# A change to a kernel

A Trainium2 kernel in raw Bass. Each change is traced through the code before it is run; then its result is given, and at the end why.

## The inputs

The reference program's inputs, by name, type and shape:

~~~text
L0_attn_x: float32 [4, 1024, 256]
L0_attn_mask: bool [512, 512]
L0_attn_Wq: float32 [256, 256]
L0_attn_Wk: float32 [256, 256]
L0_attn_Wv: float32 [256, 256]
L0_attn_Wout: float32 [256, 256]
L0_ffn_gate_w: float32 [10, 256]
L0_ffn_gate_b: float32 [10]
L0_ffn_expert_w: float32 [8, 256, 256]
L0_ffn_expert_b: float32 [8, 256]
L1_attn_Wq: float32 [256, 256]
L1_attn_Wk: float32 [16, 256]
L1_attn_Wv: float32 [16, 256]
L1_ffn_w_freq_real: float32 [256, 256]
L1_ffn_w_freq_imag: float32 [256, 256]
L1_ffn_bias: float32 [256]
~~~

## The kernel

This version passes the check below. Parts that the changes do not touch are left out, as marked.

~~~python
from contextlib import ExitStack
import numpy as np
import concourse.bass as bass
from concourse import mybir
F32 = mybir.dt.float32
BF16 = mybir.dt.bfloat16
U32 = mybir.dt.uint32
F32R = mybir.dt.float32r
ALU = mybir.AluOpType
ACT = mybir.ActivationFunctionType
AX = mybir.AxisListType
P = 128
B, S, D, H = 4, 1024, 256, 16
DH = D // H
KC = D // P
TILES = B * S // P
CHUNK = 4
CHUNKS = TILES // CHUNK
CT = CHUNK * P
HG = 4
GROUPS = B * H // HG
GF = HG * DH
HALVES = 2 * GROUPS
HQ = S // 2
KT = S // P
QT = HQ // P
PARTS = 2
Q_PARTS = (0, 0, 1)
K_PARTS = (0, 1, 0)
ROWS = len(Q_PARTS) * DH
ROW_TILE = 64
HPS = HG // 2
VW = 32
BLOCK = 32
EXPERTS, NULLS = 8, 2
GATES = EXPERTS + NULLS
EPS = 1e-5
SCALE = DH ** -0.5
SCRATCH = 9216
def ge(engine, semaphore, value):
    if isinstance(value, int) and value <= 0:
        return
    engine.wait_ge(semaphore, value)
def ge_bare(engine, semaphore, value):
    if not isinstance(value, int):
        engine.lower_val(value)
        engine.wait_ge(semaphore, 1)
    ge(engine, semaphore, value)
class Chain:
    def __init__(self, engine, semaphore):
        self.engine, self.semaphore, self.base, self.count = engine, semaphore, 0, 0
    def then(self, instruction, bare=False):
        instruction.then_inc(self.semaphore, 1)
        self.count += 1
        (ge_bare if bare else ge)(self.engine, self.semaphore, self.base + self.count)
def chunk_loop(engine, body, first, last=CHUNKS - 1, chain=None, per_chunk=0):
    lead, loops = 1, (CHUNKS - 4) // 2
    for c in range(first, lead):
        body(0, c)
    before = chain.count if chain else 0
    with engine.Fori(0, loops) as J:
        if chain:
            chain.base, chain.count = J * (2 * per_chunk), before
        body(J, lead)
        body(J, lead + 1)
        assert not chain or chain.count == before + 2 * per_chunk, (chain.count, before)
    if chain:
        chain.base = (loops - 1) * 2 * per_chunk
    for c in range(lead + 2 * loops, last + 1):
        body(0, c)
def on(J, u, by=0):
    return not isinstance(J, int) or 0 <= u + by < CHUNKS
class Memory:
    def __init__(self, nc, ctx):
        def sb(name, shape, dt=F32):
            return ctx.enter_context(nc.sbuf_tensor(name, shape, dt))
        self.x = sb("x_res", [P, TILES, D])
        self.z = sb("z_res", [P, GROUPS, KT, GF])
        self.v = sb("v_res", [P, GROUPS, KT, GF])
        self.mean = sb("mean_first", [P, TILES])
        self.rstd = sb("rstd_first", [P, TILES])
# ... lines 82 to 84 left out
        self.scratch = sb("scratch", [P, SCRATCH])
        self.ident = sb("ident", [P, P])
        self.wout = sb("wout", [P, KC, D])
        self.wq1 = sb("wq1", [P, KC, D])
        self.wk1 = sb("wk1", [P, KC, DH])
        self.wv1 = sb("wv1", [P, KC, DH])
        self.gate_w = sb("gate_w_sb", [P, KC, GATES])
# ... lines 92 to 104 stand in the diff
class Loads:
    def __init__(self, nc, ctx):
        def sem(name):
            return ctx.enter_context(nc.semaphore(name))
        self.x_first = [sem("x_loaded0"), sem("x_loaded1")]
        self.x_rest = sem("x_loaded_rest")
        self.projection, self.dft, self.rest = sem("proj_w_loaded"), sem("dft_loaded"), sem("rest_loaded")
# ... lines 112 to 118 left out
def setup(nc, m, io, loads, ones_dram):
    with ExitStack() as ctx:
# ... lines 121 to 129 left out
        def _(act):
            act.dma_start(m.ident[:, :], io["ident"]).then_inc(loads.projection, 16)
            for dst, name in ((m.wq0, "wq0"), (m.wk0, "wk0"), (m.wv0, "wv0")):
                act.dma_start(dst[:, :, :], chunked(io[name])).then_inc(loads.projection, 16)
            loads.n_projection = 16 * 4
        @block.vector
        def _(dve):
# ... lines 137 to 143 stand in the diff
        @block.gpsimd
        def _(pool):
            pool.memset(m.k_stack[96:128, :, :, :].bitcast(F32), 1.0)
def load_x(sp, m, io, c, semaphore):
# ... lines 148 to 154 stand in the diff
    experts = io["expert_w"].rearrange("e (c p) n -> p c e n", p=P)
    rest += [(m.expert_w[:, c, :, :], experts[:, c, :, :]) for c in range(KC)]
    for dst, src in rest:
        sp.dma_start(dst, src).then_inc(loads.rest, 16)
        loads.n_rest += 16
def load_filter(sp, m, io, loads):
    for dst, name in zip(dft_views(m), ("dft_cos", "dft_sin", "dft_minus_cos", "w_real", "w_imag")):
        sp.dma_start(dst, chunked(io[name])).then_inc(loads.dft, 16)
class Stacks:
    EARLY_HALVES = 2
    def __init__(self, nc, ctx, m, layer, q_dram, k_dram):
        self.m, self.shared, self.q_dram, self.k_dram = m, layer == 1, q_dram, k_dram
        self.q_loaded = [ctx.enter_context(nc.semaphore(f"q_loaded{i}_{layer}")) for i in range(4)]
        self.k_loaded = [ctx.enter_context(nc.semaphore(f"k_loaded{i}_{layer}")) for i in range(2)]
        self.ones_loaded = ctx.enter_context(nc.semaphore(f"ones_loaded_{layer}"))
        self.stored = [ctx.enter_context(nc.semaphore(f"{name}_stored_{layer}")) for name in "qk"]
# ... lines 171 to 173 left out
    def load_q(self, sp, J, r):
        slot, qh = r % 4, r % 2
        src = self.of_group(self.q_dram, 2 * J + r // 2)[:, :, :, :, qh * HQ:(qh + 1) * HQ]
        for side in range(2):
            for j, part in enumerate(Q_PARTS):
                at = side * ROW_TILE + j * DH
# ... lines 180 to 188 left out
        for side in range(2):
# ... lines 190 to 198 left out
    W = KC * D
    return [flat[:, i * W:(i + 1) * W].rearrange("p (c n) -> p c n", c=KC) for i in (10, 11, 12, 13, 14, 15, 13)]
def projection(nc, m, ctx, layer, stacks, io, loads=None, ones_dram=None):
    shared = layer == 1
# ... lines 203 to 206 left out
    XT_BANK, Q_BANK, K_BANK, V_BANK = 0, 2, 4, 6
    def sem(name):
        return ctx.enter_context(nc.semaphore(f"{name}_{layer}"))
    stats_ready, rstd_ready, xln_ready = sem("stats_ready"), sem("rstd_ready"), sem("xln_ready")
    xt_full, xt_ready = sem("xt_full"), sem("xt_ready")
# ... lines 212 to 214 left out
    low = [sem("q_low"), sem("k_low")]
    stored = stacks.stored
# ... lines 217 to 219 left out
    W = CHUNK * D
    free = m.z[:, :, :, :].rearrange("p g t n -> p (g t n)")
    xln = [free[:, (4 + i) * W:(5 + i) * W].rearrange("p (t d) -> p t d", t=CHUNK) for i in range(2)]
    xt = [cut(i * W, W).rearrange("p (c t) -> p c t", c=KC) for i in range(2)]
    parts = [cut((2 + i * PARTS) * W, W * PARTS).bitcast(F32R).rearrange(
        "p (s c t) -> p s c t", s=PARTS, c=KC) for i in range(2)]
    bn = ctx.enter_context(nc.sbuf_tensor(f"bn_{layer}", [P, CHUNK, 6], F32))
    mv = ctx.enter_context(nc.sbuf_tensor(f"mv_{layer}", [P, 2, CHUNK, 2], F32))
    var = ctx.enter_context(nc.sbuf_tensor(f"var_{layer}", [P, CHUNK], F32))
    rstd = ctx.enter_context(nc.sbuf_tensor(f"rstd_{layer}", [P, 2, CHUNK], F32))
    dve_chain, pool_chain = Chain(nc.vector, dve_steps), Chain(nc.gpsimd, pool_steps)
# ... lines 231 to 271 left out
    def gpsimd(pool, part="rest"):
        def body(J, u):
            if not on(J, u, 2):
                return
            c, nxt = 2 * J + u, u % 2
            pool.wait_ge(stats_ready, c + 3)
            pool_chain.then(pool.tensor_tensor(var[:, :], mv[:, nxt, :, 1], m.eps[:, :], ALU.add))
            pool.tensor_tensor(rstd[:, nxt, :], var[:, :], m.minus_half[:, :], ALU.pow).then_inc(rstd_ready, 1)
        if part != "rest":
            body(0, part)
            return
        chunk_loop(pool, body, EARLY - 2, chain=pool_chain, per_chunk=1)
        if loads:
            pool.memset(m.v_group[:, :, :, :, :], 0.0).then_inc(presets, 1)
            pool.wait_ge(presets, 1)
            pool.memset(m.v_group[:, :, :, :, DH:DH + 1], 1.0).then_inc(presets, 1)
    def vector(dve, part="rest"):
# ... lines 289 to 404 left out
def attention(nc, m, layer, stacks, nxt, max_dram, loads=None, io=None):
    shared = layer == 1
    S_BANK, ST_BANK, ST_BANKS, PV_BANK = 0, 4, 3, 7
    P_SLOTS = 4
    UNITS = HG * QT
    SIDE = UNITS // 2
    MAX_LOADS = 16 * 2 * PARTS
    HEAD_AT = (1, 3, 0, 2)
    with ExitStack() as ctx:
        def sem(name):
            return ctx.enter_context(nc.semaphore(f"{name}_{layer}"))
        q_loaded, k_loaded = stacks.q_loaded, stacks.k_loaded
        v_ready = sem("v_ready")
        item_full, item_done = sem("item_full"), sem("item_done")
        max_loaded = [sem(f"max_loaded{i}") for i in range(2)]
# ... lines 420 to 423 left out
        max_stored = sem("max_stored")
# ... lines 425 to 429 left out
        max_parts = ctx.enter_context(nc.sbuf_tensor(f"max_parts_{layer}", [P, 2, PARTS, BLOCK], F32R))
# ... lines 431 to 435 left out
        def fold_step(pe, k):
            which, j, i, kc = k // 8, k // 4 % 2, k // 2 % 2, k % 2
            pairs = (((w_real, cos), (w_imag, sin)), ((w_real, sin), (w_imag, minus_cos)), ((a_t, cos), (nb_t, sin)))
            left, right = pairs[which][i]
            if k == 0:
                pe.wait_ge(loads.dft, loads.n_dft)
                pe.wait_ge(item_done, starts[HALVES - 1])
# ... lines 443 to 448 left out
        FOLDS, at = {}, 0
        for where, count in zip([(HALVES - 2, s) for s in range(KT // 2, KT)] + [(HALVES - 1, s) for s in range(KT)],
                                (2, 2, 2, 2, 2, 2, 2, 2, 0, 3, 3, 2)):
            FOLDS[where] = range(at, at + count)
            at += count
        def fold_copy(act, i):
            dst, scale = ((a_t, 1.0 / D), (nb_t, 1.0 / D), (m.fold[:, :, :], 1.0))[i]
            act.wait_ge(transforms, i + 1)
            act.activation(dst, m.psum[:, FOLD_BANKS[i], :].rearrange("p (c n) -> p c n", c=KC), ACT.Copy,
                           scale=scale).then_inc(scaled if i < 2 else folded, 1)
        def items(n):
            out = []
            for s in range(KT):
                second = s < KT // 2
                half = n + 1 if second else n + 2
                if 0 <= half < HALVES:
                    out += [(s, "unit", SIDE * side + QT * second + s % QT) for side in range(2)]
                if s == 2 and 0 <= n - 1 < HALVES:
# ... lines 467 to 472 stand in the diff
        for n in range(FIRST, LAST + 1):
            starts[n] = k
            k += len(items(n))
        FULL = len(items(LOOP_FROM))
        def start_of(J, r, per=PER):
            return starts[r] if isinstance(J, int) else J * (per * FULL) + starts[r]
        def loop(engine, period, chain=None, per_period=0, per=PER):
            loops = LOOPS * PER // per
            for n in range(FIRST, LOOP_FROM):
                period(0, n)
            before = chain.count if chain else 0
            with engine.Fori(0, loops) as J:
                if chain:
                    chain.base, chain.count = J * (per * per_period), before
                for r in range(LOOP_FROM, LOOP_FROM + per):
                    period(J, r)
                assert not chain or chain.count == before + per * per_period
            if chain:
                chain.base = (loops - 1) * per * per_period
            for n in range(LOOP_FROM + per * loops, LAST + 1):
                period(0, n)
        def ring(J, r):
            base = start_of(J, r)
            shape = items(r)
            return [(s, kind, unit, base + i, (starts[r] + i) % 2) for i, (s, kind, unit) in enumerate(shape)]
        def out_at(r):
            return [i for i, it in enumerate(items(r)) if it[1] == "out"][0]
        block = ctx.enter_context(nc.Block())
        @block.sync
        def _(sp):
            def period(J, r):
                n = PER * J + r
                static = isinstance(J, int)
# ... lines 506 to 511 stand in the diff
                if not static or stacks.EARLY_HALVES <= n + 3 < HALVES:
                    stacks.load_q(sp, J, r + 3)
# ... lines 514 to 531 stand in the diff
        @block.gpsimd
        def _(pool):
            def v_copy(J, g):
                if shared:
                    b = (2 * J + g) // (GROUPS // B)
                    src = m.v[:, bass.ds(b * (GROUPS // B), 1), :, 0:DH].rearrange("p o t (h d) -> p (o t) h d", h=1)
                    src = src.to_broadcast([P, KT, HG, DH])
                else:
                    src = m.v[:, bass.ds(2 * J + g, 1), :, :].rearrange("p o t (h d) -> p (o t) h d", h=HG)
                pool.tensor_copy(m.v_group[:, g % 2, :, :, 0:DH], src).then_inc(v_ready, 1)
            def period(J, r):
                n = PER * J + r
                static = isinstance(J, int)
                if r % 2 == 0 and (not static or (n >= 2 and n // 2 + 1 < GROUPS)):
                    pool.wait_ge(pv_done, n * KT)
                    v_copy(J, r // 2 + 1)
                if not static or 0 <= n + 1 < HALVES:
                    par = (r + 1) % 2
                    ge(pool, max_loaded[par], MAX_LOADS * (2 * J + (r + 1) // 2))
                    pool.wait_ge(max_turned, n + 2)
                    new = turned[:, par, :]
                    high, low = (max_parts[:, par, i, :] for i in range(PARTS))
                    pool.tensor_tensor(high, new, m.zeros[:, :], ALU.add).then_inc(max_high, 1)
                    pool.wait_ge(max_high, n + 2)
# ... lines 556 to 562 stand in the diff
            def unit_half(J, unit, index, slot, half_r, kh):
                side, pair, t = unit // SIDE, unit // QT % HPS, unit % QT
                if kh == 0:
                    ge(pe, item_done, index - 1)
                if unit == 0 and kh == 0:
# ... lines 568 to 583 left out
            def pv(J, r, s):
                n = PER * J + r
                pe.wait_ge(exp_done, n * (KT * HG) + HG * (s + 1))
                if s == 0:
                    pe.wait_ge(v_ready, n // 2 + 1 if isinstance(J, int) else 2 * J + r // 2 + 1)
# ... lines 589 to 618 left out
            def period(J, r):
                on = 0 <= r < HALVES
                todo = ring(J, r)
                for s in range(KT):
# ... lines 623 to 645 left out
                    if not shared and r == HALVES - 1 and s == 4:
                        assert starts[r] % 2 == 0
                        pe.wait_ge(item_done, starts[r] + 1)
# ... lines 649 to 653 left out
        def _(act):
            TURNS = 2
            def take_out(J, r):
                n = TURNS * J + r
                act.wait_ge(pv_done, n * KT)
                if not (isinstance(J, int) and n - 3 < 0):
                    act.wait_ge(item_done, start_of(J, r, TURNS) - 2 * FULL + out_at(LOOP_FROM) + 1
                                if not isinstance(J, int) else starts[n - 2] + out_at(n - 2) + 1)
                act.copy(zt[(r - 1) % 2], m.psum[:, PV_BANK, :]).then_inc(zt_ready, 1)
            def period(J, r):
                n = TURNS * J + r
# ... lines 665 to 671 stand in the diff
                    for at, h in enumerate(HEAD_AT):
                        i = s * HG + at
                        act.wait_ge(st_full, n * (KT * HG) + i + 1)
                        act.activation(probs[s % P_SLOTS][:, h, :], m.psum[:, ST_BANK + i % ST_BANKS, :], ACT.Exp,
                                       scale=SCALE).then_inc(exp_done, 1)
                        if s == 1 and at == 0 and r - 1 >= 0:
                            take_out(J, r)
                    if loads and r == HALVES - 1 and s in (0, 4):
# ... lines 680 to 687 stand in the diff
                    fold_copy(act, 2)
            loop(act, period, per=TURNS)
        @block.vector
# ... lines 691 to 698 stand in the diff
                    banks = m.psum[:, S_BANK + 2 * slot:S_BANK + 2 * slot + 2, :]
                    dve.wait_ge(item_full, index + 1)
                    if kind == "unit":
                        par = (r + 1 if s < KT // 2 else r + 2) % 2
                        n = PER * J + r
                        dve.tensor_reduce(m.minus_max[:, par, unit:unit + 1], banks, AX.XY, ALU.max,
                                          negate=True).then_inc(item_done, 1)
                        if unit == UNITS - 1:
                            dve.wait_ge(item_done, index + 1)
                            ge(dve, max_split, n)
                            dve.transpose(turned[:, par, :], m.minus_max[:, par, :]).then_inc(max_turned, 1)
                    else:
                        sums = banks[:, 0, :].rearrange("p (g w) -> p g w", w=VW)
                        par = (r - 1) % 2
                        chain.then(dve.reciprocal(inverse[:, par, :], sums[:, :, DH]))
                        qh = (r - 1) % 2
                        g = 2 * J + (r - 1) // 2
                        dst = m.z[:, bass.ds(g, 1), qh * QT:(qh + 1) * QT, :].rearrange(
# ... lines 717 to 724 stand in the diff
    PAIRS = TILES // 2
    SETS = EXPERTS // 2
    W = 2 * D
    NEXT_AT = {PAIRS - 2: -2, PAIRS - 1: -1}
    GATE_STEP = 16
    def sem(name):
        return ctx.enter_context(nc.semaphore(f"mix_{name}"))
# ... lines 732 to 734 left out
    xln_ready, xt_full, xt_ready = sem("xln_ready"), sem("xt_full"), sem("xt_ready")
# ... lines 736 to 740 left out
    first_shift, first_normal, u_normal, u_added, y_normal, y_added = (
        sem("first_shift"), sem("first_normal"), sem("u_normal"), sem("u_added"), sem("y_normal"), sem("y_added"))
    y_stats, y_rstd = sem("y_stats"), sem("y_rstd")
# ... lines 744 to 748 left out
    free = m.v[:, :, :, :].rearrange("p g t n -> p (g t n)")
# ... lines 750 to 753 left out
    zs, xln = [by_tile(free, 0), by_tile(free, 1)], [by_tile(free, 2), by_tile(free, 3)]
    zt = [by_chunk(free, 4), by_chunk(free, 5)]
    u, un, first_ln = (by_tile(free, i) for i in range(6, 9))
    xt = [by_chunk(m.scratch, 0), by_chunk(m.scratch, 1)]
    yn = by_tile(m.scratch, 2)
# ... lines 759 to 762 left out
    def sb(name, shape):
        words = int(np.prod(shape[1:]))
        ap = small[:, used[0]:used[0] + words]
        used[0] += words
        assert used[0] <= W, name
        names = "abc"[:len(shape) - 1]
        return ap.rearrange(f"p ({' '.join(names)}) -> p {' '.join(names)}", **dict(zip(names, shape[1:])))
    bn = [sb(f"bn{i}", [P, 2, 6]) for i in range(3)]
    mv = [sb(f"mv{i}", [P, 2, 2]) for i in range(3)]
    var = [sb(f"var{i}", [P, 2]) for i in range(3)]
    rstd = [sb(f"rstd{i}", [P, 2]) for i in range(3)]
    minus_mean = [sb(f"minus_mean{i}", [P, 2]) for i in range(3)]
    shift = [sb(f"shift{i}", [P, 2]) for i in range(3)]
# ... lines 776 to 779 left out
    total = sb("total", [P, 2])
# ... lines 781 to 783 left out
    dve_chain, pool_chain = Chain(nc.vector, dve_steps), Chain(nc.gpsimd, pool_steps)
# ... lines 785 to 788 left out
    def loop(engine, body, first, chain=None, per_pair=0):
        lead, loops = 2, (PAIRS - 6) // 2
        for p in range(first, lead):
            body(0, p)
        before = chain.count if chain else 0
        with engine.Fori(lead // 2, lead // 2 + loops) as J:
            if chain:
                chain.base, chain.count = (J - lead // 2) * (2 * per_pair), before
            body(J, 0)
            body(J, 1)
            assert not chain or chain.count == before + 2 * per_pair, (chain.count, before)
        if chain:
            chain.base = (loops - 1) * 2 * per_pair
        for p in range(lead + 2 * loops, PAIRS + 1):
            body(0, p)
    def on(J, r, by):
        return not isinstance(J, int) or 0 <= r + by < PAIRS
    def gpsimd(pool, part="rest", follow=None):
        def take_rstd(k, stats, ready, count):
            pool.wait_ge(stats, count)
            ge(pool, ready, count - 1)
            pool.tensor_tensor(minus_mean[k][:, :], mv[k][:, :, 0], m.minus_one[:, 0:2], ALU.mult)
            pool_chain.then(pool.tensor_tensor(var[k][:, :], mv[k][:, :, 1], m.eps[:, 0:2], ALU.add))
            pool_chain.then(pool.tensor_tensor(rstd[k][:, :], var[k][:, :], m.minus_half[:, 0:2], ALU.pow))
            pool.tensor_tensor(shift[k][:, :], minus_mean[k][:, :], rstd[k][:, :], ALU.mult).then_inc(ready, 1)
# ... lines 814 to 844 left out
    def tensor(pe, part="rest"):
# ... lines 846 to 859 left out
        def turn(bank, src):
            for k in range(KC):
                for t in range(2):
                    ins = pe.transpose(m.psum[:, bank, (2 * k + t) * P:(2 * k + t + 1) * P],
                                       src[:, t, k * P:(k + 1) * P], m.ident[:, :])
            return ins
# ... lines 866 to 928 left out
    def scalar(act, part="rest"):
        def normalise(k, out, src):
            for t in range(2):
                ins = act.activation(out[:, t, :], src(t), ACT.Identity, scale=rstd[k][:, t:t + 1],
                                     bias=shift[k][:, t:t + 1])
            return ins
# ... lines 935 to 999 left out
    def vector(dve, part="rest", follow=None):
# ... lines 1001 to 1003 left out
        def statistics(k, src, done):
            dve.bn_stats(bn[k][:, 0, :], src(0))
            step(dve.bn_stats(bn[k][:, 1, :], src(1)), bare=True)
            dve.bn_aggr(mv[k][:, 0, :], bn[k][:, 0, :])
            dve.bn_aggr(mv[k][:, 1, :], bn[k][:, 1, :]).then_inc(done, 1)
# ... lines 1009 to 1092 left out
        if part == "early":
            dve.scalar_tensor_tensor(out=m.mean[:, :], in0=m.mean[:, :], scalar=-1.0, in1=m.rstd[:, :],
                                     op0=ALU.mult, op1=ALU.mult).then_inc(first_shift, 1)
            body(0, -2)
            for k in range(KC):
                dve.wait_ge(w_rounded, k + 1)
                dve.tensor_tensor(w_low[:, k, :, :], m.expert_w[:, k, :, :], w_high[:, k, :, :].bitcast(F32),
                                  ALU.subtract).then_inc(w_split, 1)
        else:
            loop(dve, body, -1, dve_chain, 15)
    def run(follow):
        with nc.Block() as block:
# ... lines 1105 to 1110 left out
            @block.scalar
            def _(act):
                scalar(act)
            @block.vector
# ... lines 1115 to 1299 stand in the diff
            @block.gpsimd
            def _(pool):
                gpsimd(pool)
            @block.tensor
# ... lines 1304 to 1307 left out
                scalar(act)
            @block.vector
            def _(dve):
                vector(dve)
# ... lines 1312 to 1318 stand in the diff
              nc.dram_tensor("k_parts1", [B, PARTS, DH, S], F32).ap()]
    ones_dram = nc.dram_tensor("ones_rows", [PARTS, 2 * HPS * S], F32).ap()
    max_dram = nc.dram_tensor("max_parts", [2, PARTS, P, BLOCK], F32).ap()
    with ExitStack() as ctx:
        m = Memory(nc, ctx)
        loads = Loads(nc, ctx)
        stacks = [Stacks(nc, ctx, m, layer, q_dram[layer], k_dram[layer]) for layer in range(2)]
        with ExitStack() as phase_ctx:
            first_weights(nc, m, phase_ctx)
            setup(nc, m, io, loads, ones_dram)
            projection(nc, m, phase_ctx, 0, stacks[0], io, loads)["run"]()
        with ExitStack() as phase_ctx:
            experts = mixture(nc, m, phase_ctx)
            attention(nc, m, 0, stacks[0], experts, max_dram, loads, io)
            second = projection(nc, m, phase_ctx, 1, stacks[1], io, ones_dram=ones_dram)
# ... lines 1334 to 1340 stand in the diff
    n = np.arange(D)
    angle = 2.0 * np.pi * (np.outer(n, n) % D) / D
    return {
        "dft_cos": np.cos(angle).astype(np.float32),
# ... lines 1345 to 1349 left out
def kernel(L0_attn_x, L0_attn_mask, L0_attn_Wq, L0_attn_Wk, L0_attn_Wv, L0_attn_Wout, L0_ffn_gate_w, L0_ffn_gate_b,
# ... lines 1351 to 1365 left out
    feed, io = {}, {}
# ... lines 1367 to 1369 left out
        io[name] = nc.dram_tensor(f"in_{name}", a.shape, mybir.dt.from_np(a.dtype), kind="ExternalInput").ap()
# ... lines 1371 to 1374 left out
~~~

## The check

Each version is built for the chip and then run in the instruction-level simulator with its race detector on. The run must end, and the outputs must be finite and agree with the reference within bounds. A version can fail by a data race, a semaphore race, a deadlock, NaN or inf, wrong values, a read of memory that it has not written, or a refusal by the build. The simulator fills memory that was never written with NaN and refuses most reads of bytes that still belong to an earlier tile.

## Change 1, to the kernel above

~~~diff
--- before.py
+++ after.py
@@ -92,13 +92,12 @@
         self.gate_b = sb("gate_b_sb", [P, GATES])
         self.expert_w = sb("expert_w_sb", [P, KC, EXPERTS, D])
         self.expert_b = sb("expert_b_sb", [EXPERTS, D])
-        self.bias = sb("bias_sb", [1, D])
         self.index = sb("index_row", [P, EXPERTS])
         self.fold = sb("fold", [P, KC, D])
         self.eps = sb("eps_col", [P, CHUNK])
         self.minus_half = sb("minus_half", [P, CHUNK])
         self.minus_one = sb("minus_one", [P, CHUNK])
-        self.ones = sb("ones_row", [1, P])
+        self.per_word = sb("per_word", [P, CHUNK])
         self.zeros = sb("zeros", [P, BLOCK])
         self.minus_max = sb("minus_max", [P, 2, BLOCK])
         self.psum = ctx.enter_context(nc.psum_tensor("psum", [P, 8, 512], F32))
@@ -137,7 +136,7 @@
             dve.memset(m.eps[:, :], EPS)
             dve.memset(m.minus_half[:, :], -0.5)
             dve.memset(m.minus_one[:, :], -1.0)
-            dve.memset(m.ones[:, :], 1.0)
+            dve.memset(m.per_word[:, :], 1.0 / D)
             dve.memset(m.zeros[:, :], 0.0)
             dve.memset(m.minus_max[:, :, :], 0.0)
             dve.memset(m.k_stack[32:64, :, :, :].bitcast(F32), 1.0).then_inc(loads.ones_set, 1)
@@ -148,7 +147,7 @@
     x_view = io["x"].rearrange("(t p) d -> p t d", p=P)
     sp.dma_start(m.x[:, c * CHUNK:(c + 1) * CHUNK, :], x_view[:, c * CHUNK:(c + 1) * CHUNK, :]).then_inc(semaphore, 16)
 def load_later_weights(sp, m, io, loads):
-    rest = [(m.gate_b[:, :], io["gate_b"]), (m.bias[:, :], io["bias"]),
+    rest = [(m.gate_b[:, :], io["gate_b"]),
             (m.index[:, :], io["index"]), (m.expert_b[:, :], io["expert_b"])]
     for dst, name in ((m.wout, "wout"), (m.wq1, "wq1"), (m.wk1, "wk1"), (m.wv1, "wv1"), (m.gate_w, "gate_w")):
         rest.append((dst[:, :, :], chunked(io[name])))
@@ -467,6 +466,7 @@
                     out.append((s, "out", None))
             return out
         FIRST, LAST = -2, HALVES
+        FRONT_AT = {first + i: (c, i) for c, first in enumerate((8, 11, 16, 19, 24, 27)) for i in range(3)}
         LOOP_FROM, PER = 1, 4
         LOOPS = (HALVES - 2 - LOOP_FROM) // PER
         starts, k = {}, 0
@@ -506,6 +506,8 @@
                 ge(sp, st_full, n * KT * HG)
                 if r == FIRST:
                     stacks.load_k(sp, 0, 1)
+                    if shared:
+                        nxt["sync"](sp, "bias")
                 if loads and r == HALVES - 3:
                     sp.wait_ge(v_ready, GROUPS)
                     load_filter(sp, m, io, loads)
@@ -514,18 +516,18 @@
                 if r % 2 == 0 and (not static or (n >= 2 and n // 2 + 1 < GROUPS)):
                     stacks.load_k(sp, J, r // 2 + 1)
                 if not static or 0 <= n + 1 < HALVES:
-                    nxt = (r + 1) % 2
+                    par = (r + 1) % 2
                     sp.wait_ge(max_split, n + 2)
-                    sp.dma_start(max_dram[nxt, :, :, :].rearrange("s k c -> k s c"),
-                                 max_parts[:, nxt, :, :].bitcast(F32)).then_inc(max_stored, 16)
+                    sp.dma_start(max_dram[par, :, :, :].rearrange("s k c -> k s c"),
+                                 max_parts[:, par, :, :].bitcast(F32)).then_inc(max_stored, 16)
                     sp.wait_ge(max_stored, 16 * (n + 2))
                     for side in (1, 0):
                         for part in range(PARTS):
                             row = side * ROW_TILE + ROWS + part
                             dst = m.q_stack[row:row + 1, (r + 1) % 4, :, :].bitcast(F32)
-                            src = max_dram[nxt, part, :, :].rearrange("(b u) c -> u b c", u=BLOCK)
+                            src = max_dram[par, part, :, :].rearrange("(b u) c -> u b c", u=BLOCK)
                             sp.dma_start(dst.rearrange("o h (t b c) -> o (h t) b c", t=QT, c=BLOCK),
-                                         src[side * SIDE:(side + 1) * SIDE, :, :]).then_inc(max_loaded[nxt], 16)
+                                         src[side * SIDE:(side + 1) * SIDE, :, :]).then_inc(max_loaded[par], 16)
             for i in range(2):
                 sp.wait_ge(stacks.stored[i], 16 * CHUNKS)
             loop(sp, period)
@@ -556,7 +558,20 @@
                     pool.tensor_tensor(low, new, high.bitcast(F32), ALU.subtract).then_inc(max_split, 1)
             v_copy(0, 0)
             v_copy(0, 1)
-            loop(pool, period)
+            if not shared:
+                loop(pool, period)
+                nxt["gpsimd"](pool, "early")
+                return
+            nxt["gpsimd"](pool, "bias")
+            for n in range(FIRST, LAST + 1):
+                period(0, n)
+                if n not in FRONT_AT:
+                    continue
+                c, stage = FRONT_AT[n]
+                if stage == 0:
+                    done = GROUPS // B * 2 * (c // 2) + 2 * (GROUPS // B) - 1 + c % 2
+                    pool.wait_ge(item_done, starts[done] + out_at(done) + 1)
+                nxt["gpsimd"](pool, "front", c, stage)
             nxt["gpsimd"](pool, "early")
         @block.tensor
         def _(pe):
@@ -665,7 +680,8 @@
                 if not 0 <= r < HALVES:
                     if r == HALVES:
                         take_out(J, r)
-                        nxt["scalar"](act, "x1")
+                        if not shared:
+                            nxt["scalar"](act, "x1")
                     return
                 for s in range(KT):
                     ge(act, pv_done, n * KT + s - P_SLOTS + 1)
@@ -680,8 +696,6 @@
                         fold_copy(act, s // 4)
                     if not shared and r == HALVES - 1 and s == 5:
                         nxt["scalar"](act, "turned")
-                    if shared and r == HALVES - 1 and s == 0:
-                        nxt["scalar"](act, "z")
                 if not shared and r == HALVES - 1:
                     nxt["scalar"](act, "u")
                     nxt["scalar"](act, "weights")
@@ -691,8 +705,6 @@
         def _(dve):
             chain = Chain(dve, dve_steps)
             def period(J, r):
-                if shared and r == HALVES - 1:
-                    nxt["vector"](dve, -2)
                 if not shared and r == HALVES:
                     nxt["vector"](dve, "early")
                 for s, kind, unit, index, slot in ring(J, r):
@@ -717,8 +729,9 @@
                             "p o t (h d) -> p (o t h) d", d=DH)
                         inv = inverse[:, par, :].rearrange("p (g o) -> p g o", o=1).to_broadcast([P, UNITS, DH])
                         dve.tensor_tensor(dst, sums[:, :, 0:DH], inv, ALU.mult).then_inc(item_done, 1)
-                    if shared and r == HALVES - 3 and s == 5 and unit >= SIDE:
-                        nxt["vector"](dve, -3)
+                if shared and r == HALVES - 1:
+                    dve.wait_ge(item_done, starts[r] + out_at(r) + 1)
+                    nxt["vector"](dve, "early")
             loop(dve, period, chain, 1)
 def mixture(nc, m, ctx):
     ZT_BANK, U_BANK, XT_BANK, GATE_BANK, E_BANK = 0, 1, 2, 3, 4
@@ -1115,185 +1128,227 @@
             def _(dve):
                 vector(dve, follow=follow)
     return {"gpsimd": gpsimd, "tensor": tensor, "scalar": scalar, "vector": vector, "run": run}
-def spectral(nc, m, ctx, out):
+def spectral(nc, m, ctx, io, out):
     XT_BANK, Y_BANK = 0, 4
+    FRONTS = CHUNKS - 2
+    LOW_ROW = 32
+    G = GROUPS // B
     def sem(name):
         return ctx.enter_context(nc.semaphore(f"spec_{name}"))
     z_stats, z_rstd, x_stats, x_rstd, y_stats, y_rstd = (
         sem("z_stats"), sem("z_rstd"), sem("x_stats"), sem("x_rstd"), sem("y_stats"), sem("y_rstd"))
-    z_normal, x_added, xln_ready, xt_full, xt_ready, y_full, y_normal = (
-        sem("z_normal"), sem("x_added"), sem("xln_ready"), sem("xt_full"), sem("xt_ready"), sem("y_full"),
-        sem("y_normal"))
-    res_ready = sem("res_ready")
-    stored = sem("stored")
+    front_ready, xln_ready, xt_full, xt_ready, y_full, y_normal = (
+        sem("front_ready"), sem("xln_ready"), sem("xt_full"), sem("xt_ready"), sem("y_full"), sem("y_normal"))
+    res_ready, stored = sem("res_ready"), sem("stored")
+    bias_cleared, bias_loaded = sem("bias_cleared"), sem("bias_loaded")
     dve_steps, pool_steps = sem("dve_steps"), sem("pool_steps")
     W = CHUNK * D
-    def tiles(memory, i):
-        return memory[:, i * W:(i + 1) * W].rearrange("p (t d) -> p t d", t=CHUNK)
+    def tiles(words):
+        return words.rearrange("p (t d) -> p t d", t=CHUNK)
+    def grouped(chunk):
+        return chunk.rearrange("p t (g n) -> p g t n", g=G)
+    SLOT = KT * GF
     free = m.v[:, :, :, :].rearrange("p g t n -> p (g t n)")
-    xln, zn = tiles(free, 0), tiles(free, 1)
-    yn = [tiles(m.scratch, 0), tiles(m.scratch, 1)]
+    dead = m.z[:, :, :, :].rearrange("p g t n -> p (g t n)")
+    at = {0: free[:, 0:W], 1: free[:, 2 * SLOT:2 * SLOT + W], 6: free[:, 6 * SLOT:6 * SLOT + W],
+          7: free[:, 8 * SLOT:8 * SLOT + W]}
+    at.update({c: dead[:, (c - 2) * W:(c - 1) * W] for c in range(2, FRONTS)})
+    xln = [tiles(at[c]) for c in range(CHUNKS)]
+    zn = tiles(free[:, 4 * SLOT:4 * SLOT + W])
+    squares = free[:, 5 * SLOT:5 * SLOT + W].rearrange("p (g t n) -> p g t n", g=G, t=CHUNK)
+    partial = free[:, 7 * SLOT:7 * SLOT + W // 2].rearrange("p (g t n) -> p g t n", g=G // 2, t=CHUNK)
+    yn = [tiles(m.scratch[:, i * W:(i + 1) * W]) for i in range(2)]
     xt = [m.scratch[:, (2 + i) * W:(3 + i) * W].rearrange("p (c t) -> p c t", c=KC) for i in range(2)]
-    def sb(name, shape):
-        return ctx.enter_context(nc.sbuf_tensor(f"spec_{name}", shape, F32))
-    bn = [sb(f"bn{i}", [P, CHUNK, 6]) for i in range(3)]
+    def sb(name, shape, dt=F32):
+        return ctx.enter_context(nc.sbuf_tensor(f"spec_{name}", shape, dt))
+    bn = [sb(f"bn{i}", [P, 2, CHUNK, 6]) for i in range(3)]
     mv = [sb(f"mv{i}", [P, 2, CHUNK, 2]) for i in range(3)]
     var = [sb(f"var{i}", [P, CHUNK]) for i in range(3)]
-    minus_mean = [sb(f"minus_mean{i}", [P, CHUNK]) for i in range(3)]
+    minus_mean = sb("minus_mean", [P, CHUNK])
     rstd = [sb(f"rstd{i}", [P, 2, CHUNK]) for i in range(3)]
-    shift = [sb(f"shift{i}", [P, 2, CHUNK]) for i in range(3)]
-    LAST = CHUNKS
+    shift = sb("shift", [P, 2, CHUNK])
+    front_mean, front_rstd = sb("front_mean", [P, CHUNK]), sb("front_rstd", [P, CHUNK])
+    bias = sb("bias", [LOW_ROW + 1, D])
+    bias_parts = sb("bias_parts", [LOW_ROW + 1, D], F32R)
+    ones = sb("ones", [LOW_ROW + 1, P], F32R)
     dve_chain, pool_chain = Chain(nc.vector, dve_steps), Chain(nc.gpsimd, pool_steps)
-    def is_last(J, u):
-        return isinstance(J, int) and 2 * J + u == LAST
-    def gpsimd(pool, part="rest"):
+    def x_chunk(c):
+        return m.x[:, c * CHUNK:(c + 1) * CHUNK, :]
+    def z_chunk(c):
+        return m.z[:, c // 2 * G:(c // 2 + 1) * G, c % 2 * CHUNK:(c % 2 + 1) * CHUNK, :]
+    def gpsimd(pool, part="rest", c=None, stage=None):
+        then = pool_chain.then
+        def per_token(ap):
+            return ap.rearrange("p (o t q) -> p o t q", o=1, q=1).to_broadcast([P, G, CHUNK, GF])
+        def total(src):
+            then(pool.tensor_tensor(partial, src[:, 0:2], src[:, 2:4], ALU.add))
+            first = partial[:, 0]
+            then(pool.tensor_tensor(first, first, partial[:, 1], ALU.add))
+            width = GF // 2
+            while width:
+                left, right = first[:, :, 0:width], first[:, :, width:2 * width]
+                then(pool.tensor_tensor(left, left, right, ALU.add))
+                width //= 2
+            return first[:, :, 0]
+        def centre(dst, src):
+            then(pool.tensor_tensor(front_mean[:, :], total(src), m.per_word[:, :], ALU.mult))
+            then(pool.tensor_tensor(dst, src, per_token(front_mean[:, :]), ALU.subtract))
+        def spread(src):
+            then(pool.tensor_tensor(squares, src, src, ALU.mult))
+            return total(squares)
+        def inverse_spread(sums):
+            then(pool.tensor_tensor(front_rstd[:, :], sums, m.per_word[:, :], ALU.mult))
+            then(pool.tensor_tensor(front_rstd[:, :], front_rstd[:, :], m.eps[:, :], ALU.add))
+            then(pool.tensor_tensor(front_rstd[:, :], front_rstd[:, :], m.minus_half[:, :], ALU.pow))
+        def front(c, stage):
+            z, x, normal = z_chunk(c), grouped(x_chunk(c)), grouped(xln[c])
+            if stage == 0:
+                centre(z, z)
+                spread(z)
+            elif stage == 1:
+                inverse_spread(partial[:, 0, :, 0])
+                then(pool.tensor_tensor(z, z, per_token(front_rstd[:, :]), ALU.mult))
+                then(pool.tensor_tensor(x, x, z, ALU.add))
+                centre(normal, x)
+            else:
+                inverse_spread(spread(normal))
+                pool.tensor_tensor(normal, normal, per_token(front_rstd[:, :]), ALU.mult).then_inc(front_ready, 1)
         def take_rstd(k, par, stats, ready, count):
             pool.wait_ge(stats, count)
-            if isinstance(count, int):
-                ge(pool, ready, count - 1)
-            pool.tensor_tensor(minus_mean[k][:, :], mv[k][:, par, :, 0], m.minus_one[:, :], ALU.mult)
-            pool_chain.then(pool.tensor_tensor(var[k][:, :], mv[k][:, par, :, 1], m.eps[:, :], ALU.add))
-            pool_chain.then(pool.tensor_tensor(rstd[k][:, par, :], var[k][:, :], m.minus_half[:, :], ALU.pow))
-            pool.tensor_tensor(shift[k][:, par, :], minus_mean[k][:, :], rstd[k][:, par, :],
-                               ALU.mult).then_inc(ready, 1)
-        def body(J, u):
-            c = 2 * J + u
-            if on(J, u, -1):
-                take_rstd(2, (u + 1) % 2, y_stats, y_rstd, c)
-            if on(J, u, 3):
-                take_rstd(0, (u + 1) % 2, z_stats, z_rstd, c + 4)
-            if on(J, u, 2):
-                take_rstd(1, u % 2, x_stats, x_rstd, c + 3)
-            if on(J, u, -1) and not is_last(J, u):
-                old = (u + 1) % 2
-                pool.wait_ge(y_normal, c)
-                x_chunk = m.x[:, bass.ds((c - 1) * CHUNK, CHUNK), :]
-                pool.tensor_tensor(x_chunk, x_chunk, yn[old], ALU.add).then_inc(res_ready, 1)
-        if part == "early":
-            body(0, -3)
-            body(0, -2)
+            ge(pool, ready, count - 1)
+            if k == 2:
+                pool.tensor_tensor(minus_mean[:, :], mv[k][:, par, :, 0], m.minus_one[:, :], ALU.mult)
+            then(pool.tensor_tensor(var[k][:, :], mv[k][:, par, :, 1], m.eps[:, :], ALU.add))
+            last = pool.tensor_tensor(rstd[k][:, par, :], var[k][:, :], m.minus_half[:, :], ALU.pow)
+            if k == 2:
+                then(last)
+                ge(pool, y_normal, count - 2)
+                last = pool.tensor_tensor(shift[:, par, :], minus_mean[:, :], rstd[k][:, par, :], ALU.mult)
+            last.then_inc(ready, 1)
+        def y_part(c):
+            take_rstd(2, c % 2, y_stats, y_rstd, c + 1)
+        if part == "bias":
+            pool.memset(ones[:, :].bitcast(F32), 1.0)
+            pool.memset(bias[:, :], 0.0).then_inc(bias_cleared, 1)
+            pool.wait_ge(bias_loaded, 32)
+            none = m.zeros[0:LOW_ROW + 1, :].rearrange("p (o n) -> p o n", o=1).to_broadcast(
+                [LOW_ROW + 1, D // BLOCK, BLOCK])
+            then(pool.tensor_tensor(bias_parts[:, :].rearrange("p (o n) -> p o n", n=BLOCK),
+                                    bias[:, :].rearrange("p (o n) -> p o n", n=BLOCK), none, ALU.add))
+            low = slice(LOW_ROW, LOW_ROW + 1)
+            then(pool.tensor_tensor(bias_parts[low, :], bias[low, :], bias_parts[low, :].bitcast(F32), ALU.subtract))
+        elif part == "front":
+            front(c, stage)
+        elif part == "early":
+            take_rstd(0, 0, z_stats, z_rstd, 1)
+            take_rstd(1, 0, x_stats, x_rstd, 1)
         else:
-            chunk_loop(pool, body, -1, LAST, pool_chain, 6)
-    def tensor(pe, part="rest"):
-        def body(J, u):
-            c = 2 * J + u
-            def product(t):
-                dst = m.psum[:, Y_BANK + 2 * (u % 2) + t // 2, (t % 2) * D:(t % 2 + 1) * D]
+            take_rstd(0, 1, z_stats, z_rstd, 2)
+            y_part(0)
+            take_rstd(1, 1, x_stats, x_rstd, 2)
+            for c in range(1, CHUNKS):
+                y_part(c)
+    def tensor(pe):
+        def turn(c):
+            if c < FRONTS:
+                pe.wait_ge(front_ready, c + 1)
+            else:
+                pe.wait_ge(xln_ready, c - FRONTS + 1)
+            ge(pe, xt_ready, c - 1)
+            for t in range(CHUNK):
                 for k in range(KC):
-                    pe.matmul(dst, xt[u % 2][:, k, t * P:(t + 1) * P], m.fold[:, k, :],
-                              start=(k == 0), stop=False)
-                return pe.matmul(dst, m.ones[:, :], m.bias[:, :], start=False, stop=True)
-            if on(J, u):
-                pe.wait_ge(xt_ready, c + 1)
-                for t in range(CHUNK - 1):
-                    product(t)
-            if on(J, u, 1):
-                pe.wait_ge(xln_ready, c + 2)
-                ge(pe, xt_ready, c + 1)
-                for t in range(CHUNK):
-                    for k in range(KC):
-                        ins = pe.transpose(m.psum[:, XT_BANK + k, t * P:(t + 1) * P],
-                                           xln[:, t, k * P:(k + 1) * P], m.ident[:, :])
-                ins.then_inc(xt_full, 1)
-            if on(J, u):
-                product(CHUNK - 1).then_inc(y_full, 1)
-        chunk_loop(pe, body, -1, LAST)
-    def scalar(act, part="rest"):
-        def normalise(k, par, out, src):
+                    ins = pe.transpose(m.psum[:, XT_BANK + 2 * (c % 2) + k, t * P:(t + 1) * P],
+                                       xln[c][:, t, k * P:(k + 1) * P], m.ident[:, :])
+            ins.then_inc(xt_full, 1)
+        def product(c):
+            ge(pe, y_normal, c - 1)
+            pe.wait_ge(xt_ready, c + 1)
             for t in range(CHUNK):
-                ins = act.activation(out(t), src(t), ACT.Identity, scale=rstd[k][:, par, t:t + 1],
-                                     bias=shift[k][:, par, t:t + 1])
-            return ins
-        def by_group(ap):
-            return ap.rearrange("p (g n) -> p g n", g=GROUPS // B)
-        def z_norm(J, u):
-            c = 2 * J + u
-            if on(J, u, 2):
-                b, qt = J + (u + 2) // 2, u % 2 * CHUNK
-                act.wait_ge(z_rstd, c + 3)
-                ge(act, x_added, c + 2)
-                normalise(0, u % 2, lambda t: by_group(zn[:, t, :]),
-                          lambda t: m.z[:, bass.ds(b * (GROUPS // B), GROUPS // B), qt + t, :]
-                          ).then_inc(z_normal, 1)
-        def x_norm(J, u):
-            c = 2 * J + u
-            if on(J, u, 1):
-                act.wait_ge(x_rstd, c + 2)
-                ge(act, xt_full, c + 1)
-                normalise(1, (u + 1) % 2, lambda t: xln[:, t, :],
-                          lambda t: m.x[:, bass.ds((c + 1) * CHUNK + t, 1), :].rearrange("p o d -> p (o d)")
-                          ).then_inc(xln_ready, 1)
-        def copy_xt(J, u):
-            c = 2 * J + u
-            if on(J, u, 1):
-                act.wait_ge(xt_full, c + 2)
-                ge(act, y_full, c)
-                act.copy(xt[(u + 1) % 2], m.psum[:, XT_BANK:XT_BANK + 2, :]).then_inc(xt_ready, 1)
-        def body(J, u):
-            c = 2 * J + u
-            z_norm(J, u)
-            x_norm(J, u)
-            if on(J, u, -1):
-                old = (u + 1) % 2
-                act.wait_ge(y_rstd, c)
-                bank = Y_BANK + 2 * old
-                normalise(2, old, lambda t: yn[old][:, t, :],
-                          lambda t: m.psum[:, bank + t // 2, (t % 2) * D:(t % 2 + 1) * D]).then_inc(y_normal, 1)
-            copy_xt(J, u)
-        if part == "rest":
-            z_norm(0, -1)
-            copy_xt(0, -1)
-            chunk_loop(act, body, 0, LAST)
-        elif part == "z":
-            z_norm(0, -2)
-        else:
-            x_norm(0, -1)
+                dst = m.psum[:, Y_BANK + 2 * (c % 2) + t // 2, (t % 2) * D:(t % 2 + 1) * D]
+                pe.matmul(dst, ones[:, :], bias_parts[:, :], start=True, stop=False)
+                for k in range(KC):
+                    ins = pe.matmul(dst, xt[c % 2][:, k, t * P:(t + 1) * P], m.fold[:, k, :],
+                                    start=False, stop=(k == KC - 1))
+            ins.then_inc(y_full, 1)
+        turn(0)
+        for c in range(CHUNKS):
+            if c + 1 < CHUNKS:
+                turn(c + 1)
+            product(c)
+    def scalar(act):
+        def copy_xt(c):
+            act.wait_ge(xt_full, c + 1)
+            ge(act, y_full, c - 1)
+            act.copy(xt[c % 2], m.psum[:, XT_BANK + 2 * (c % 2):XT_BANK + 2 * (c % 2) + 2, :]).then_inc(xt_ready, 1)
+        def y_norm(c):
+            act.wait_ge(y_rstd, c + 1)
+            ge(act, res_ready, c - 1)
+            bank = Y_BANK + 2 * (c % 2)
+            for t in range(CHUNK):
+                ins = act.activation(yn[c % 2][:, t, :], m.psum[:, bank + t // 2, (t % 2) * D:(t % 2 + 1) * D],
+                                     ACT.Identity, scale=rstd[2][:, c % 2, t:t + 1], bias=shift[:, c % 2, t:t + 1])
+            ins.then_inc(y_normal, 1)
+        copy_xt(0)
+        copy_xt(1)
+        for c in range(CHUNKS):
+            y_norm(c)
+            if c + 2 < CHUNKS:
+                copy_xt(c + 2)
     def vector(dve, part="rest"):
         def statistics(k, par, src, done):
             for t in range(CHUNK):
-                ins = dve.bn_stats(bn[k][:, t, :], src(t))
-            dve_chain.then(ins, bare=True)
+                ins = dve.bn_stats(bn[k][:, par, t, :], src(t))
+            dve_chain.then(ins)
             for t in range(CHUNK):
-                ins = dve.bn_aggr(mv[k][:, par, t, :], bn[k][:, t, :])
+                ins = dve.bn_aggr(mv[k][:, par, t, :], bn[k][:, par, t, :])
             ins.then_inc(done, 1)
-        def body(J, u):
-            c = 2 * J + u
-            if on(J, u, -1):
-                old = (u + 1) % 2
-                bank = Y_BANK + 2 * old
-                if not on(J, u, 2):
-                    ge(dve, y_stats, c - 1)
-                ge_bare(dve, y_full, c)
-                statistics(2, old, lambda t: m.psum[:, bank + t // 2, (t % 2) * D:(t % 2 + 1) * D], y_stats)
-            if on(J, u, 3):
-                b, qt = J + (u + 3) // 2, (u + 3) % 2 * CHUNK
-                statistics(0, (u + 1) % 2,
-                           lambda t: m.z[:, bass.ds(b * (GROUPS // B), GROUPS // B), qt + t, :], z_stats)
-            if on(J, u, 2):
-                dve.wait_ge(z_normal, c + 3)
-                x_chunk = m.x[:, bass.ds((c + 2) * CHUNK, CHUNK), :]
-                dve.tensor_tensor(x_chunk, x_chunk, zn, ALU.add).then_inc(x_added, 1)
-                ge_bare(dve, x_added, c + 3)
-                statistics(1, u % 2, lambda t: m.x[:, bass.ds((c + 2) * CHUNK + t, 1), :], x_stats)
-            if is_last(J, u):
-                old = (u + 1) % 2
-                dve.wait_ge(y_normal, c)
-                x_chunk = m.x[:, (c - 1) * CHUNK:c * CHUNK, :]
-                dve.tensor_tensor(x_chunk, x_chunk, yn[old], ALU.add).then_inc(res_ready, 1)
-        if part == "rest":
-            chunk_loop(dve, body, -1, LAST, dve_chain, 3)
-        else:
-            body(0, part)
+        def normalise(k, par, out, src):
+            for t in range(CHUNK):
+                ins = dve.tensor_scalar(out(t), src(t), mv[k][:, par, t, 0:1], rstd[k][:, par, t:t + 1],
+                                        ALU.subtract, ALU.mult)
+            return ins
+        def z_part(c):
+            statistics(0, c % 2, lambda t: z_chunk(c)[:, :, t, :], z_stats)
+        def x_part(c):
+            dve.wait_ge(z_rstd, c - FRONTS + 1)
+            dve_chain.then(normalise(0, c % 2, lambda t: zn[:, t, :].rearrange("p (g n) -> p g n", g=G),
+                                     lambda t: z_chunk(c)[:, :, t, :]))
+            dve_chain.then(dve.tensor_tensor(x_chunk(c), x_chunk(c), zn, ALU.add))
+            statistics(1, c % 2, lambda t: x_chunk(c)[:, t, :], x_stats)
+        def x_norm(c):
+            dve.wait_ge(x_rstd, c - FRONTS + 1)
+            normalise(1, c % 2, lambda t: xln[c][:, t, :], lambda t: x_chunk(c)[:, t, :]).then_inc(xln_ready, 1)
+        def y_part(c):
+            dve.wait_ge(y_full, c + 1)
+            bank = Y_BANK + 2 * (c % 2)
+            statistics(2, c % 2, lambda t: m.psum[:, bank + t // 2, (t % 2) * D:(t % 2 + 1) * D], y_stats)
+        def add(c):
+            dve.wait_ge(y_normal, c + 1)
+            dve.tensor_tensor(x_chunk(c), x_chunk(c), yn[c % 2], ALU.add).then_inc(res_ready, 1)
+        if part == "early":
+            z_part(CHUNKS - 2)
+            x_part(CHUNKS - 2)
+            x_norm(CHUNKS - 2)
+            return
+        z_part(CHUNKS - 1)
+        y_part(0)
+        x_part(CHUNKS - 1)
+        for c in range(1, CHUNKS):
+            y_part(c)
+            if c == 1:
+                x_norm(CHUNKS - 1)
+            add(c - 1)
+        add(CHUNKS - 1)
     def sync(sp, part="rest"):
+        if part == "bias":
+            sp.wait_ge(bias_cleared, 1)
+            for row in (0, LOW_ROW):
+                sp.dma_start(bias[row:row + 1, :], io["bias"]).then_inc(bias_loaded, 16)
+            return
         out_view = out.rearrange("(c t p) d -> c p t d", p=P, t=CHUNK)
-        def body(J, u):
-            if not on(J, u, -1):
-                return
-            c = 2 * J + u
-            sp.wait_ge(res_ready, c)
-            sp.dma_start(out_view[bass.ds(c - 1, 1), :, :, :].rearrange("o p t d -> p (o t) d"),
-                         m.x[:, bass.ds((c - 1) * CHUNK, CHUNK), :]).then_inc(stored, 16)
-        chunk_loop(sp, body, 0, LAST)
+        for c in range(CHUNKS):
+            sp.wait_ge(res_ready, c + 1)
+            sp.dma_start(out_view[c], x_chunk(c)).then_inc(stored, 16)
         sp.wait_ge(stored, 16 * CHUNKS)
     def run():
         with nc.Block() as block:
@@ -1312,7 +1367,7 @@
             @block.sync
             def _(sp):
                 sync(sp)
-    return {"gpsimd": gpsimd, "scalar": scalar, "vector": vector, "run": run}
+    return {"gpsimd": gpsimd, "vector": vector, "sync": sync, "run": run}
 def build(nc, io, out):
     q_dram = [nc.dram_tensor(f"q_parts{i}", [B, PARTS, D, S], F32).ap() for i in range(2)]
     k_dram = [nc.dram_tensor("k_parts0", [B, PARTS, D, S], F32).ap(),
@@ -1334,7 +1389,7 @@
             experts["run"](second)
             second["run"]()
         with ExitStack() as phase_ctx:
-            last = spectral(nc, m, phase_ctx, out)
+            last = spectral(nc, m, phase_ctx, io, out)
             attention(nc, m, 1, stacks[1], last, max_dram)
             last["run"]()
 def constants():
~~~

### Trace

1. Hunks in order.
 - Memory: `m.bias` and `m.ones` go; `m.per_word` [128,4] comes.
 - Setup: the memset of `m.ones` becomes `m.per_word` = 1/256.
 - `load_later_weights`: one DMA fewer.
 - Attention: `FRONT_AT` added; sync gains a `"bias"` call and renames `nxt` to `par`; the shared Pool walk is unrolled with fronts; ACT drops the shared calls; DVE calls `"early"` once, in period 31.
 - `spectral`: rewritten. Six chunks are normalised on Pool during attention, two on DVE; XT banks 0-3, Y banks 4-7; bias becomes two F32R rows; loops are unrolled.
 - `build`: `io` is passed.

2. Removed names. `loads.n_rest += 16` counts the list as built, so the shorter list keeps its waits right. The printed reads of `m.ones` and `m.bias` were in the old spectral product and are gone. Left-out lines cannot be checked. `per_word` is written in setup's block, long before layer 1.

3. Name shadowing. Does `nxt["sync"](sp, "bias")` meet a local `nxt` in `period`? The assignment is now `par = (r + 1) % 2` and all its printed uses are renamed. The dict returns gpsimd, vector, sync and run; the ACT call `"x1"` is guarded by `not shared`. No missing key in printed lines.

4. Bias start-up. Pool does the v_copies, memsets `ones` and `bias`, increments `bias_cleared`, then waits `bias_loaded` 32. Sync in period -2 waits `bias_cleared` 1 and issues two DMAs of 16 each: 32. Sync needs nothing from Pool's period -2 before that, so no cycle. Row 0 and row 32 both hold the bias, the other rows 0. The first add gives the rounded value; row 32 is then overwritten by `bias - rounded`. The contraction over 33 rows of ones gives high + low. `m.zeros[0:33]` broadcasts to [33,8,32], matching `bias` split by n=32. Partition starts are 0 and 32. The F32R ones written through `bitcast(F32)` have the same form as `k_stack`.

5. Pool unrolling. With J=0 and r=n, `v_copy(0, n//2+1)` gives g up to 15 at n=28, and the static guards stop n=30. `MAX_LOADS * ((n+1)//2)` is the looped value. The pool chain never enters a Fori, so its count stays a plain integer.

6. Front readiness. Chunks 0..5 give `done` = 7, 8, 15, 16, 23, 24. Out item r writes half r-1: r=7 is group 3, qh 0, the last piece of chunk 0; r=8 is its qh 1; r=24 is half 23, group 11, qh 1, the last of chunk 5. The fronts start at n=8, 11, 16, 19, 24, 27, each later than `done`. DVE reaches those outs without needing Pool's later work, so there is no deadlock.

7. Overlap in `m.v` (SLOT=512 words, W=1024). xln[0] is slots 0-1, xln[1] 2-3, zn 4-5, squares 5-6, xln[6] 6-7, partial slot 7 (512 words), xln[7] 8-9. Squares overlaps both zn and xln[6], and partial overlaps xln[6]. Can DVE write zn while Pool still squares? `x_part(6)` first waits `z_rstd` 1, which Pool posts in `"early"` after front(5,2) at n=29, whose squares and sums are chained. That closes both overlaps. Layer 1 reads v only from slots 0, 4, 8, 12. Slot 0 is last copied for g=3 at n=4, before xln[0] at n=9. Slot 4 is last copied at n=12 and slot 8 at n=20; zn and xln[7] come later. Slot 12 is untouched.

8. Overlap in `m.z`. xln[2..5] take words 0..4095, groups 0..7. xln[2] and xln[3] are written at n=17 and 20 over batch 0, consumed by fronts 0 and 1 at n<=13. xln[4] and xln[5] land at n=25 and 28 over batch 1, consumed by n=21. Chunks 4-7 live in groups 8..15. No live z is lost.

9. Front arithmetic. `total` folds [128,4,4,64] to [128,2,4,64], then to [128,4,64], then widths 32..1: eight chained steps giving 256-element sums. `partial[:, 0, :, 0]` survives from stage 0 to stage 1, since Pool's periods write other buffers. z is centred, scaled, added to x; x is centred into `normal`, squared, scaled. This is LN(z)+x and then its LN, with D = g*64+n as z is laid out. Patterns have three free dimensions at most; the layout is named `s3s3d3`, three 3-D patterns, and the v_copy broadcast already has three. All operands are SBUF.

10. DVE early. Period 31 contains only its out item; half 30 finishes group 15 qh 0, so chunk 6 is whole. DVE waits its own increment, then `z_stats` 1 → Pool → `z_rstd` 1 → x_part → `x_stats` 1 → `x_rstd` 1 → `xln_ready` 1. Pool's periods 31 and 32 wait for nothing from DVE period 32, so it reaches `"early"`. r=31 is outside the Fori (periods 1..28). Chunk 7 is whole after period 32 and is read in the next block.

11. Final block, c=0. PE turns 0 and 1 into banks 0-1 and 2-3, ACT copies both, product(0) writes banks 4-5. DVE: z_part(7), y_part(0), x_part(7). Pool: z_rstd 2, y_rstd 1, x_rstd 2, the same order. x_norm(7) follows y_part(1), which needs product(1) and turn(2) only. turn(7) needs `xln_ready` 2 much later. At c=4: product waits `y_normal` 3, copy_xt waits `y_full` 3, y_norm waits `res_ready` 3, all produced earlier. Last: add(7) after `y_normal` 8, `res_ready` 8, and sync waits `stored` 128.

12. Suspicion: Pool's pow writes `rstd[2][:, par]` before `ge(pool, y_normal, count - 2)`. Can ACT's y_norm(c-2) still be reading it as scale? Pool entered on `y_stats` c+1, so y_full reached c+1, and product(c) had waited `y_normal` c-1, meaning y_norm(c-2) finished. Ordered. The same path covers `mv[2]` and the Y banks. `minus_mean` has one slot, and `y_rstd` >= c implies shift(c-1) was written.

13. PSUM. XT banks: turn(c) waits `xt_ready` c-1, so copy(c-2) is done. Two products share a bank, each with `start=True` first. The Trainium skill's PSUM page says a first_mm clears bits, not data, over the whole bank; t=0's group is finished before t=1 opens, so its data stays. F32R and F32 matmuls add into the same fp32 columns. ACT and DVE reads of one Y bank are separated by `y_rstd`.

14. Same-engine reads. x_part chains normalise, add and bn_stats with waits. `mv` as pointer scalar is read after `z_rstd`, which follows its completion. `add(c)` on Pool-written x is ordered through `front_ready`, PE and ACT. The Trainium skill's GPSIMD warning concerns reading another core's partitions; every front works within its own.

15. Space. Spectral grows from 768 to 3552 bytes per partition, while the global set loses about 1.5 KiB. The full total is in left-out lines; growth is near 1.3 KiB in that phase.

16. Weighing. No fault was met. The riskiest new access is zn and xln[6] laid over Pool's squares and partial, closed by `dve.wait_ge(z_rstd, c - FRONTS + 1)` with Pool posting only after all fronts. What remains is legality of the F32R bias group and unseen uses of the removed names. The forecast is a pass.

Verdict before the run: it passes the check (chance of passing: 80 in 100).

### Result

The version passed the check. It also gave the right result on a Trainium2 chip.

## Why change 1 passed

A near version failed with a data race:

~~~text
RaceCondition: Single-core race (core 0)
READ(z_res) without proper synchronization with prior op WRITE(z_res) which is DVE instruction #2200, but this READ is only synchronized with DVE instructions through #2199.
Prior Instruction I-11279 : DVE TensorTensor wait:S[dve_steps_att_1]>=31 out=[dt.float32@z_res_set+7680:[[8192, 128], [1, 256]]] in=[dt.float32@psum_set:[[4096, 128], [32, 16], [1, 16]], dt.float32@inverse_1_set:[[32, 128], [1, 16], [0, 16]]] op=AluOpType.mult  update:S[item_done_1]++1
Current Instruction I-11280 : DVE BNStats out=[dt.float32@spec_bn0_set:[[24, 128], [1, 6]]] in=[dt.float32@z_res_set+6144:[[8192, 128], [512, 4], [1, 64]]] 
~~~

From that version to this one (the hunks that bear on the fault; 7 others are left out):

~~~diff
--- before.py
+++ after.py
@@ -731,4 +731,5 @@
                         dve.tensor_tensor(dst, sums[:, :, 0:DH], inv, ALU.mult).then_inc(item_done, 1)
                 if shared and r == HALVES - 1:
+                    dve.wait_ge(item_done, starts[r] + out_at(r) + 1)
                     nxt["vector"](dve, "early")
             loop(dve, period, chain, 1)
~~~

The version could most easily break where DVE goes from attention's z write in period 31 into its own first read of z for spectral. In period 31 the only item is the "out" item, writing group 15, qh 0, at words 7680 to 7935 of `z_res`. `nxt["vector"](dve, "early")` then runs `z_part(6)`. Its first `bn_stats` starts at 6144 and takes 64 words in each of four groups 512 apart, so its last run is 7680 to 7743.

The near version lacked `dve.wait_ge(item_done, starts[r] + out_at(r) + 1)`. Its message names exactly this pair: I-11279, the `tensor_tensor` that writes `z_res+7680` and increments `item_done_1`, and I-11280, the `BNStats` read, synchronized only through DVE #2199 where the write is #2200. With the wait, the write has completed before the read starts.

The rule comes from the VectorE page of the Trainium skill and from the message: queue order and the DRAIN do not make a same-engine read after write safe. The passing version also ran correctly on a chip. The near version on a chip: not run.

The Pool overlays in `m.v` are separately kept apart by `dve.wait_ge(z_rstd, c - FRONTS + 1)`.

The trace in hindsight. The forecast was right. Step 10 decided it: it found that period 31 holds only its out item and that "DVE waits its own increment" before `z_part(6)`, the very wait the near version lacked. Step 16 picked the zn and xln[6] overlay as riskiest; that is also closed by its wait. Steps 2 and 15 rested partly on left-out lines, for other reads of `m.ones` and `m.bias` and for the space total; the pass settles both. It also settles step 16's doubt on the legality of the F32R bias group.

To carry over. When a new phase's reads are moved directly behind the previous phase's last write on VectorE, overlap their address ranges and look for a wait that covers that write, such as one on its own increment, or an explicit drain; issue order on the engine does not cover it.
